# A change to a kernel

A Trainium2 kernel in raw Bass. Each change is traced through the code before it is run; then its result is given, and at the end why.

## The inputs

From the reference program:

~~~python
kernel_name = 'mk_seq_postln_d1_jaxref_r8_c23313'
_drawn_inputs = setup_inputs
def setup_inputs(seed: int=0):
    np.random.seed(seed)
    _w = jnp.asarray
    def _L0_attn_setup():
        import math
        import jax, jax.numpy as jnp
        import numpy as np
        B, C, D = (4, 256, 128)
        DQ = DV = 64
        H = 16
        key = jax.random.key(seed)
        kx, kq, kk, kv, kw = jax.random.split(key, 5)
        x = jax.random.normal(kx, (B, C, D), dtype=jnp.float32)
        Q = jax.random.normal(kq, (DQ, D, H), dtype=jnp.float32) / math.sqrt(D)
        K = jax.random.normal(kk, (DQ, D, H), dtype=jnp.float32) / math.sqrt(D)
        V = jax.random.normal(kv, (DV, D, H), dtype=jnp.float32) / math.sqrt(D)
        W = jax.random.normal(kw, (D, DV, H), dtype=jnp.float32) / math.sqrt(DV)
        return {'x': x, 'Q': Q, 'K': K, 'V': V, 'W': W}
    _L0_attn_in = _L0_attn_setup()
    def _L0_ffn_setup():
        import jax, jax.numpy as jnp
        import numpy as np
        B, T, C, H, E, K = (4, 128, 128, 512, 8, 2)
        key = jax.random.key(seed)
        ks = jax.random.split(key, 5)
        scale = 0.02
        return {'x': jax.random.normal(ks[0], (B, T, C), dtype=jnp.float32), 'Wg': jax.random.normal(ks[1], (C, E), dtype=jnp.float32) * scale, 'W1': jax.random.normal(ks[2], (E, C, H), dtype=jnp.float32) * scale, 'W3': jax.random.normal(ks[3], (E, C, H), dtype=jnp.float32) * scale, 'W2': jax.random.normal(ks[4], (E, H, C), dtype=jnp.float32) * scale}
    _L0_ffn_in = _L0_ffn_setup()
    _d = {'L0_attn_x': _L0_attn_in['x'], 'L0_attn_Q': _L0_attn_in['Q'], 'L0_attn_K': _L0_attn_in['K'], 'L0_attn_V': _L0_attn_in['V'], 'L0_attn_W': _L0_attn_in['W'], 'L0_ffn_Wg': _L0_ffn_in['Wg'], 'L0_ffn_W1': _L0_ffn_in['W1'], 'L0_ffn_W3': _L0_ffn_in['W3'], 'L0_ffn_W2': _L0_ffn_in['W2']}
    _x0 = _d['L0_attn_x']
    _d['L0_attn_x'] = jax.random.normal(jax.random.fold_in(jax.random.key(seed), 1), (32, 256, 128), dtype=_x0.dtype)
    del _x0
    return _d
def setup_inputs(seed=0):
    import zlib
    import numpy as np
    out = dict(_drawn_inputs(seed))
    spreads = {}
    factors = {'L0_attn_Q': 8.0,
     'L0_attn_K': 8.0,
     'L0_ffn_Wg': 7.786,
     'L0_ffn_W1': 6.866,
     'L0_ffn_W3': 6.826,
     'L0_ffn_W2': 6.834}
    for name, (base, spread) in spreads.items():
        noise = np.random.default_rng([zlib.crc32(name.encode()), seed]).standard_normal(out[name].shape)
        drawn = base * np.exp(spread * noise) if base else spread * noise
        out[name] = jnp.asarray(drawn.astype(out[name].dtype))
    for name, factor in factors.items():
        out[name] = (out[name] * factor).astype(out[name].dtype)
    return out
~~~

## The kernel

This version passes the check below. Parts that the changes do not touch are left out, as marked.

~~~python
from contextlib import ExitStack
import concourse.bass as bass
from concourse import mybir
F32 = mybir.dt.float32
F32R = mybir.dt.float32r
BF16 = mybir.dt.bfloat16
I32 = mybir.dt.int32
U32 = mybir.dt.uint32
ALU = mybir.AluOpType
ACT = mybir.ActivationFunctionType
AX = mybir.AxisListType
P = 128
BIG = 1.0e30
EPS = 1e-05
def wait_alone(eng, met, *waits):
    waits = [(s, c if isinstance(c, int) else eng.to_reg(c)) for s, c in waits]
    eng.wait_ge(met, 1)
    for s, c in waits:
        if not isinstance(c, int) or c > 0:
            eng.wait_ge(s, c)
def attention_phase(nc, ctx, keep, xT, x, wq, wk, wv, wz, wg, w1, w3, w2, x1_dram, slot_list):
    NB, C, D = x.shape
    N = NB * C
    E = wg.shape[1]
    F = w1.shape[2]
# ... lines 26 to 31 stand in the diff
    RAW = 8
    REGION = N
    def sb(name, shape, dt=F32):
        return ctx.enter_context(nc.sbuf_tensor(name, shape, dt))
    def sem(name):
        return ctx.enter_context(nc.semaphore(name))
# ... lines 38 to 59 stand in the diff
    veps = [sb(f"veps{i}", [P, TC]) for i in range(2)]
    rstd = [sb(f"rstd{i}", [P, TC]) for i in range(2)]
# ... lines 62 to 84 left out
    ones_b = sb("ones_b", [P, P], BF16)
    x1_cen = [sb(f"x1_cen{i}", [P, TC, D]) for i in range(2)]
# ... lines 87 to 100 stand in the diff
    xt_landed = [sem(f"xt_landed{i}") for i in range(2)]
    xr_landed = [sem(f"xr_landed{i}") for i in range(2)]
# ... lines 103 to 125 stand in the diff
    veps_done = sem("veps_done")
# ... lines 127 to 130 left out
    x1T_evac = sem("x1T_evac")
# ... lines 132 to 135 left out
    onehot_ready = sem("onehot_ready")
# ... lines 137 to 139 left out
    place_ready = sem("place_ready")
# ... lines 141 to 143 left out
    blank_ready = sem("blank_ready")
# ... lines 145 to 150 stand in the diff
    block = ctx.enter_context(nc.Block())
    def wait(eng, s, count):
# ... lines 153 to 159 stand in the diff
    class At:
        def __init__(self, i, k, first, last):
            self.i, self.k, self.first, self.last = i, k, first, last
            self.kb, self.hp = k // NP, k % NP
        def pair(self, off):
            return self.i * (2 * NP) + (self.k + off)
        def has(self, off):
            return (not self.first or self.k + off >= 0) and (not self.last or self.k + off < 2 * NP)
        def batch(self, off):
            return self.i * 2 + (self.kb + off)
        def has_batch(self, off):
            return (not self.first or self.kb + off >= 0) and (not self.last or self.kb + off < 2)
        def has_route(self, hp):
            return self.k % (2 * NP) == {7: 7, 2: NP + 2, 3: NP + 3}[hp] and not (self.first and self.k < 2 * NP)
        def trip(self):
            return self.i + (self.k // (2 * NP) - 1)
        def hp_of(self, off):
            return (self.k + off) % NP
        def par(self, off):
            return (self.k + off) % 2
        def bpar(self, off):
            return (self.kb + off) % 2
    def trips(eng, step, tail):
# ... lines 183 to 187 left out
        for k in range(2 * NP + tail):
            step(At(TRIPS - 1, k, False, True))
# ... lines 190 to 198 stand in the diff
            sp.dma_start(x_res[j][:], x[bass.ds(b, 1)].rearrange("b (t p) d -> p (b t) d", p=P)).then_inc(xr_landed[j], 16)
        def step(at):
            if at.hp != 0:
                return
            if at.has_batch(1):
                wait(sp, xt_split, at.batch(0))
                load_xT(at.batch(1), at.bpar(1))
            if at.has_batch(-1):
                wait(sp, x1_ready, at.batch(0))
                sp.dma_start(x1_dram[bass.ds(at.batch(-1), 1)].rearrange("b (t p) d -> p (b t) d", p=P),
                             x1_cur[at.bpar(-1)][:]).then_inc(x1_stored[at.bpar(-1)], 16)
            if at.has_batch(1):
                wait(sp, r_ready, at.batch(0))
                load_x(at.batch(1), at.bpar(1))
        load_xT(0, 0)
        load_x(0, 0)
        sp.dma_start(wg_sb[:], wg).then_inc(wg_landed, 16)
        trips(sp, step, 1 + NP)
        for j in range(2):
            sp.wait_ge(x1_stored[j], 16 * TRIPS)
# ... lines 219 to 238 stand in the diff
        nc.gpsimd.memset(blank[:], 0).then_inc(blank_ready, 1)
        pool.wait_ge(blank_ready, 1)
        nc.gpsimd.iota(blank[:, :, 1], pattern=[[1, rows]], base=2 * N, channel_multiplier=rows).then_inc(blank_ready, 1)
        pool.wait_ge(blank_ready, 2)
        pool.dma_start(slot_list.rearrange("(p r) w -> p r w", r=rows), blank[:]).then_inc(blank_stored, 16)
        nc.gpsimd.iota(entry[:, :, 0], pattern=[[P, GROUPS // 2], [0, 2]], base=0, channel_multiplier=1).then_inc(route_init, 1)
        nc.gpsimd.iota(entry[:, :, 1], pattern=[[P, GROUPS // 2], [N, 2]], base=0, channel_multiplier=1).then_inc(route_init, 1)
        nc.gpsimd.iota(entry_step[:], pattern=[[0, GROUPS * 2]], base=P * GROUPS // 2, channel_multiplier=0).then_inc(route_init, 1)
        nc.gpsimd.iota(desc_i[:], pattern=[[0, GROUPS // 2], [-1, E]], base=E, channel_multiplier=0).then_inc(route_init, 1)
# ... lines 248 to 258 stand in the diff
            nc.gpsimd.tensor_tensor(w_lo[m][:, e], raw_piece(n), w_hi[m][:, e].bitcast(F32), ALU.subtract).then_inc(f_ready, 1)
            if n + RAW < len(pieces):
                pool.wait_ge(f_ready, n + 1)
                load_piece(n + RAW)
        def scatter(t):
# ... lines 264 to 270 left out
            nc.gpsimd.tensor_tensor(entry[:, :, 0:2], entry[:, :, 0:2], entry_step[:], ALU.add).then_inc(entry_next, 1)
# ... lines 272 to 278 stand in the diff
            if at.first and 2 * at.k < len(pieces):
                for n in (2 * at.k, 2 * at.k + 1):
                    split_piece(n)
            if at.has_route(3):
                scatter(at.trip())
            if at.hp != 0:
                return
            if at.has_batch(1):
                split(at.batch(1), at.bpar(1), (at.i + (at.kb + 1) // 2) * 16 + 16)
            if at.has_batch(-1):
                j = at.bpar(-1)
                b = at.batch(-1)
                wait(pool, stats_done, b + 1)
                if not (at.first and at.kb < 3):
                    wait(pool, x1_stored[j], at.i * 16 + ((at.kb - 1) // 2) * 16)
                nc.gpsimd.tensor_tensor(veps[j][:], mv[j][:, :, 1], eps[:], ALU.add).then_inc(veps_done, 1)
# ... lines 295 to 297 left out
                nc.gpsimd.tensor_tensor(x1_cen[j][:], r_sb[j][:], mv[j][:, :, 0:1].to_broadcast([P, TC, D]),
                                        ALU.subtract).then_inc(cen_done, 1)
                pool.wait_ge(cen_done, b + 1)
# ... lines 301 to 371 stand in the diff
            if at.has_route(7):
# ... lines 373 to 428 stand in the diff
                    last = nc.vector.bn_stats(stats[j][:, t], r_sb[j][:, t])
                last.then_inc(bn_done, 1)
                wait_alone(dve, consts, (bn_done, b + 1))
# ... lines 432 to 438 stand in the diff
            if at.has_route(7):
                choose(at.trip())
# ... lines 441 to 466 left out
        def assign(t):
# ... lines 468 to 484 left out
            nc.vector.tensor_tensor(w[:, :, 1], w[:, :, 0], egap[:], ALU.mult).then_inc(entry_ready, 1)
            assert n[0] == STEPS
# ... lines 487 to 493 stand in the diff
    def _(pe):
        def project(at, off):
            n = at.pair(off)
            cols = slice(at.hp_of(off) * P, at.hp_of(off) * P + P)
# ... lines 498 to 504 stand in the diff
                nc.tensor.matmul(out, hi[:, cols], xT_hi[j][:], start=True, stop=False)
                nc.tensor.matmul(out, lo[:, cols], xT_hi[j][:], start=False, stop=False)
                last = nc.tensor.matmul(out, hi[:, cols], xT_lo[j][:], start=False, stop=True)
            last.then_inc(qk_done, 1)
        def scores(at):
# ... lines 510 to 530 stand in the diff
            last.then_inc(pT_done, 1)
        def values(at, off):
            n = at.pair(off)
# ... lines 534 to 624 stand in the diff
                for g in range(GROUPS):
                    last = nc.tensor.matmul(M[:, (g + 1) * E:(GROUPS + 1) * E].rearrange("p (g e) -> p g e", e=E), ones_b[:],
# ... lines 627 to 646 stand in the diff
    D = x1.shape[2]
    A = F // P
    REGION = N
    RING = 8
# ... lines 651 to 654 left out
    def sb(name, shape, dt=F32):
        return ctx.enter_context(nc.sbuf_tensor(name, shape, dt))
    def ps(name):
        return ctx.enter_context(nc.psum_tensor(name, [P, 512], F32))
    def sem(name):
        return ctx.enter_context(nc.semaphore(name))
    ident = sb("ident2", [P, P])
# ... lines 662 to 678 left out
    xg = [sb(f"xg{i}", [P, D]) for i in range(RING)]
    xg_hi = [sb(f"xg_hi{i}", [P, P], F32R) for i in range(RING)]
# ... lines 681 to 688 stand in the diff
    XT, HT, YO = ps("psXT"), ps("psHT"), ps("psYO")
    consts = sem("consts2")
# ... lines 691 to 698 left out
    up_done = sem("up_done")
# ... lines 700 to 707 stand in the diff
    block = ctx.enter_context(nc.Block())
    def wait(eng, s, value):
        if not isinstance(value, int) or value > 0:
            eng.wait_ge(s, value)
    class At:
        def __init__(self, i, k, first, last):
            self.i, self.k, self.first, self.last = i, k, first, last
        def tile(self, off):
            return self.i * RING + (self.k + off)
        def has(self, off):
            return (not self.first or self.k + off >= 0) and (not self.last or self.k + off < RING)
        def ring(self, off, n=RING):
            return (self.k + off) % n
        def use(self, off):
            return self.i + (self.k + off) // RING
# ... lines 723 to 745 left out
        nc.gpsimd.affine_select(out=ident[:], in_=ident[:], compare_op=ALU.not_equal, fill=1.0, base=0,
                                pattern=[[-1, P]], channel_multiplier=1).then_inc(consts, 1)
# ... lines 748 to 764 left out
    def _(act):
# ... lines 766 to 769 left out
        def step(at):
# ... lines 771 to 777 left out
            if at.has(-2):
                act.wait_ge(down_done, at.tile(-1))
                wait(act, y_stored, (at.tile(-2) - RING + 1) * 16)
                r = at.ring(-2)
                nc.scalar.activation(y_sb[r][:], YO[:, 0:D], ACT.Copy, scale=entry[r][:, 2:3].bitcast(F32)).then_inc(y_ready, 1)
            if at.has(-1):
# ... lines 784 to 790 stand in the diff
    @block.vector
    def _(dve):
# ... lines 793 to 822 left out
        def step(at):
            if at.has(0):
                j = at.ring(0, 2)
                dve.wait_ge(gate_done, at.tile(1))
                wait(dve, hidT_done, at.tile(-1))
# ... lines 828 to 837 stand in the diff
    @block.tensor
    def _(pe):
        def transpose_x(at, off):
            r = at.ring(off)
            pe.wait_ge(x_gathered[r], at.use(off) * 16 + 16)
            wait(pe, xT_split, at.tile(off))
# ... lines 844 to 846 left out
        def up(at):
# ... lines 848 to 850 left out
            wait(pe, hid_ready, at.tile(-1))
            for out, hi, lo in ((H1[j], w1_hi, w1_lo), (H3[j], w3_hi, w3_lo)):
                w_h, w_l = (w[:, e].rearrange("p e f -> p (e f)") for w in (hi, lo))
                nc.tensor.matmul(out[:], xg_hi[r][:], w_h, start=True, stop=False)
                nc.tensor.matmul(out[:], xg_lo[r][:], w_h, start=False, stop=False)
                last = nc.tensor.matmul(out[:], xg_hi[r][:], w_l, start=False, stop=True)
            last.then_inc(up_done, 1)
# ... lines 858 to 878 stand in the diff
                up(at)
# ... lines 880 to 890 left out
def finish_phase(nc, ctx, x1, y, out):
    NB, C, D = x1.shape
# ... lines 893 to 895 left out
    def sb(name, shape, dt=F32):
        return ctx.enter_context(nc.sbuf_tensor(name, shape, dt))
    def sem(name):
        return ctx.enter_context(nc.semaphore(name))
# ... lines 900 to 913 left out
    consts = sem("consts3")
# ... lines 915 to 924 left out
    block = ctx.enter_context(nc.Block())
# ... lines 926 to 988 left out
def program(nc, xT, x, wq, wk, wv, wz, wg, w1, w3, w2, out):
    NB, C, D = x.shape
    N = NB * C
    E, _, F = w1.shape
    x1 = nc.dram_tensor("x1", [NB, C, D], F32).ap()
    slot_list = nc.dram_tensor("slot_list", [E * N + P, 3], U32).ap()
    y = nc.dram_tensor("y", [2 * N + E * N + P, D], F32).ap()
    with ExitStack() as ctx:
# ... lines 997 to 1004 stand in the diff
            attention_phase(nc, inner, keep, xT, x, wq, wk, wv, wz, wg, w1, w3, w2, x1, slot_list)
# ... lines 1006 to 1009 left out
def kernel(**inputs):
# ... lines 1011 to 1015 left out
    lay = {
        "xT": x.transpose(0, 2, 1),
# ... lines 1018 to 1025 stand in the diff
        "w2": _np.asarray(inputs["L0_ffn_W2"]),
    }
# ... lines 1028 to 1037 left out
~~~

## The check

Each version is built for the chip and then run in the instruction-level simulator with its race detector on. The run must end, and the outputs must be finite and agree with the reference within bounds. A version can fail by a data race, a semaphore race, a deadlock, NaN or inf, wrong values, a read of memory that it has not written, or a refusal by the build. The simulator fills memory that was never written with NaN and refuses most reads of bytes that still belong to an earlier tile.

## Change 1, to the kernel above

~~~diff
--- before.py
+++ after.py
@@ -26,6 +26,7 @@
     GROUPS = 2 * (C // P) * 2
     H, HD = 16, 64
     NP = H // 2
+    UC = 8
     TC = C // P
     TRIPS = NB // 2
     SCALE = 1.0 / P
@@ -38,22 +39,19 @@
     w_raw = sb("w_raw", [P, 4, H * HD])
     wq_hi, wq_lo = sb("wq_hi", [P, H * HD], F32R), sb("wq_lo", [P, H * HD], F32R)
     wk_hi, wk_lo = sb("wk_hi", [P, H * HD], F32R), sb("wk_lo", [P, H * HD], F32R)
-    wv_hi, wv_lo = sb("wv_hi", [P, H * HD], F32R), sb("wv_lo", [P, H * HD], F32R)
-    wz_s = sb("wz_s", [P, NP, D])
+    wvz_hi, wvz_lo = sb("wvz_hi", [P, H * D], F32R), sb("wvz_lo", [P, H * D], F32R)
     xT_raw = [sb(f"xT_raw{i}", [P, C]) for i in range(2)]
     xT_hi = [sb(f"xT_hi{i}", [P, C], F32R) for i in range(2)]
     xT_lo = [sb(f"xT_lo{i}", [P, C], F32R) for i in range(2)]
     x_res = [sb(f"x_res{i}", [P, TC, D]) for i in range(2)]
-    qk_hi = [sb(f"qk_hi{i}", [P, 2 * C], F32R) for i in range(2)]
-    qk_lo = [sb(f"qk_lo{i}", [P, 2 * C], F32R) for i in range(2)]
+    qk_sb = [sb(f"qk_sb{i}", [P, 2 * C]) for i in range(2)]
     nmax = [sb(f"nmax{i}", [P, 2, 2]) for i in range(2)]
     p_sb = [sb(f"p_sb{i}", [P, 2, 384]) for i in range(2)]
     pT_sb = [sb(f"pT_sb{i}", [P, 2, 384]) for i in range(2)]
-    v_sb = [sb(f"v_sb{i}", [P, TC, H, HD + 1]) for i in range(2)]
-    rinv = [sb(f"rinv{i}", [P, TC, 2]) for i in range(2)]
-    yn = [sb(f"yn{i}", [P, TC, 2, HD]) for i in range(2)]
-    yT_sb = [sb(f"yT_sb{i}", [P, C]) for i in range(2)]
-    zT_sb = sb("zT_sb", [P, C])
+    u_sb = [sb(f"u_sb{i}", [P, TC, H * D]) for i in range(2)]
+    wv_raw, wz_raw = (u_sb[1][0:HD, t].rearrange("v (h d) -> v h d", d=D) for t in range(2))
+    rsum = [sb(f"rsum{i}", [P, 2, 2]) for i in range(2)]
+    rinv = [sb(f"rinv{i}", [P, 2, 2]) for i in range(2)]
     r_sb = [sb(f"r_sb{i}", [P, TC, D]) for i in range(2)]
     stats = [sb(f"stats{i}", [P, TC, 6]) for i in range(2)]
     mv = [sb(f"mv{i}", [P, TC, 2]) for i in range(2)]
@@ -87,14 +85,14 @@
     neghalf = sb("neghalf", [P, TC])
     eps = sb("eps", [P, TC])
     ident = sb("ident", [P, P])
-    ident_b = sb("ident_b", [P, P], BF16)
-    mask = sb("mask", [P, 2, P], BF16)
+    mask = sb("mask", [P, 2 * P])
     S = [ctx.enter_context(nc.psum_tensor(f"psS{i}", [P, 2, 512], F32)) for i in range(2)]
     QK = ctx.enter_context(nc.psum_tensor("psQK", [P, 512], F32))
-    Y = ctx.enter_context(nc.psum_tensor("psY", [P, 512], F32))
-    Z = ctx.enter_context(nc.psum_tensor("psZ", [P, 512], F32))
+    Z = [ctx.enter_context(nc.psum_tensor(f"psZ{i}", [P, 512], F32)) for i in range(2)]
     M = ctx.enter_context(nc.psum_tensor("psM", [P, 512], F32))
+    WVZ = [S[n // 2][:, n % 2] for n in range(4)]
     w_landed = sem("w_landed")
+    wvz_landed = sem("wvz_landed")
     w_hi_done = sem("w_hi_done")
     w_ready = sem("w_ready")
     consts = sem("consts")
@@ -103,23 +101,19 @@
     xt_hi_done = sem("xt_hi_done")
     xt_split = sem("xt_split")
     qk_done = sem("qk_done")
-    qk_hi_done = sem("qk_hi_done")
-    qk_split = sem("qk_split")
+    qk_evac = sem("qk_evac")
     scores_done = sem("scores_done")
     max_done = sem("max_done")
     p_ready = sem("p_ready")
     pT_done = sem("pT_done")
     pT_evac = sem("pT_evac")
-    y_done = sem("y_done")
     rinv_done = sem("rinv_done")
-    y_norm = sem("y_norm")
-    yT_done = sem("yT_done")
-    yT_evac = sem("yT_evac")
+    p_scaled = sem("p_scaled")
     z_step = sem("z_step")
-    z_evac = sem("z_evac")
-    v_done = sem("v_done")
-    v_evac = sem("v_evac")
-    zb_done = sem("zb_done")
+    wvz_done = sem("wvz_done")
+    wvz_hi_done = sem("wvz_hi_done")
+    u_done = sem("u_done")
+    u_evac = sem("u_evac")
     r_ready = sem("r_ready")
     bn_done = sem("bn_done")
     stats_done = sem("stats_done")
@@ -145,6 +139,7 @@
     blank_stored = sem("blank_stored")
     route_init = sem("route_init")
     f_landed = [sem(f"f_landed{i}") for i in range(RAW)]
+    w2_landed = sem("w2_landed")
     f_hi_done = sem("f_hi_done")
     f_ready = sem("f_ready")
     x1_stored = [sem(f"x1_stored{i}") for i in range(2)]
@@ -153,7 +148,7 @@
         if not isinstance(count, int) or count > 0:
             eng.wait_ge(s, count)
     w_hi, w_lo, count = keep["w_hi"], keep["w_lo"], keep["count"]
-    pieces = [(m, e) for m in range(3) for e in range(E)]
+    pieces = [(m, e) for m in range(2) for e in range(E)]
     def raw_piece(n):
         n %= RAW
         return w_raw[:, n // 2, (n % 2) * F:(n % 2 + 1) * F]
@@ -190,9 +185,10 @@
     DRAIN = NP + 4
     @block.sync
     def _(sp):
-        for n, w in enumerate((wq, wk, wv)):
+        for n, w in enumerate((wq, wk)):
             sp.dma_start(w_raw[:, n], w).then_inc(w_landed, 16)
-        sp.dma_start(w_raw[:, 3].rearrange("p (n d) -> p n d", d=D), wz.rearrange("(n p) d -> p n d", p=P)).then_inc(w_landed, 16)
+        for dst, w in ((wv_raw, wv), (wz_raw, wz)):
+            sp.dma_start(dst, w).then_inc(wvz_landed, 16)
         def load_xT(b, j):
             sp.dma_start(xT_raw[j][:], xT[bass.ds(b, 1)].rearrange("b p c -> p (b c)")).then_inc(xt_landed[j], 16)
         def load_x(b, j):
@@ -219,20 +215,16 @@
     @block.gpsimd
     def _(pool):
         nc.gpsimd.memset(ident[:], 0.0).then_inc(consts, 1)
-        nc.gpsimd.memset(ident_b[:], 0.0).then_inc(consts, 1)
         nc.gpsimd.memset(mask[:], 0.0).then_inc(consts, 1)
         nc.gpsimd.memset(tri[:], 1.0).then_inc(consts, 1)
         nc.gpsimd.memset(ones_b[:], 1.0).then_inc(consts, 1)
         nc.gpsimd.memset(neghalf[:], -0.5).then_inc(consts, 1)
         nc.gpsimd.memset(eps[:], EPS).then_inc(consts, 1)
-        for j in range(2):
-            nc.gpsimd.memset(v_sb[j][:, :, :, HD:HD + 1], 1.0).then_inc(consts, 1)
-        pool.wait_ge(consts, 9)
-        for m in (ident, ident_b):
-            nc.gpsimd.affine_select(out=m[:], in_=m[:], compare_op=ALU.not_equal, fill=1.0, base=0,
-                                    pattern=[[-1, P]], channel_multiplier=1).then_inc(consts, 1)
-        nc.gpsimd.affine_select(out=mask[:], in_=mask[:], compare_op=ALU.is_ge, fill=BIG, base=0,
-                                pattern=[[0, 2], [-1, P]], channel_multiplier=1).then_inc(consts, 1)
+        pool.wait_ge(consts, 6)
+        nc.gpsimd.affine_select(out=ident[:], in_=ident[:], compare_op=ALU.not_equal, fill=1.0, base=0,
+                                pattern=[[-1, P]], channel_multiplier=1).then_inc(consts, 1)
+        nc.gpsimd.affine_select(out=mask[:, P:], in_=mask[:, P:], compare_op=ALU.is_ge, fill=BIG, base=0,
+                                pattern=[[-1, P]], channel_multiplier=1).then_inc(consts, 1)
         nc.gpsimd.affine_select(out=tri[:], in_=tri[:], compare_op=ALU.is_gt, fill=0.0, base=0,
                                 pattern=[[1, P]], channel_multiplier=-1).then_inc(consts, 1)
         rows = slot_list.shape[0] // P
@@ -248,11 +240,7 @@
         nc.gpsimd.iota(region_i[:], pattern=[[REGION, E]], base=0, channel_multiplier=0).then_inc(route_init, 1)
         def load_piece(n):
             m, e = pieces[n]
-            src = (w1[e], w3[e], w2[e].rearrange("(a p) c -> p a c", p=P))[m]
-            dst = raw_piece(n)
-            if m == 2:
-                dst = dst.rearrange("p (a c) -> p a c", c=D)
-            pool.dma_start(dst, src).then_inc(f_landed[n % RAW], 16)
+            pool.dma_start(raw_piece(n), (w1, w3)[m][e]).then_inc(f_landed[n % RAW], 16)
         def split_piece(n):
             m, e = pieces[n]
             pool.wait_ge(f_hi_done, n + 1)
@@ -272,7 +260,7 @@
         def split(b, j, n_trip):
             pool.wait_ge(xt_landed[j], n_trip)
             wait(pool, qk_done, (b - 1) * NP)
-            wait(pool, v_done, (b - 1) * 4)
+            wait(pool, u_done, (b - 1) * UC)
             pool.wait_ge(xt_hi_done, b + 1)
             nc.gpsimd.tensor_tensor(xT_lo[j][:], xT_raw[j][:], xT_hi[j][:].bitcast(F32), ALU.subtract).then_inc(xt_split, 1)
         def step(at):
@@ -301,71 +289,57 @@
                 nc.gpsimd.tensor_tensor(x1_cur[j][:], x1_cen[j][:], rstd[j][:].unsqueeze(2).to_broadcast([P, TC, D]),
                                         ALU.mult).then_inc(x1_ready, 1)
         split(0, 0, 16)
-        pool.wait_ge(w_ready, 4)
+        pool.wait_ge(w_ready, 2)
         for n in range(RAW):
             load_piece(n)
+        for e in range(E):
+            pool.dma_start(keep["w2"][:, e].rearrange("p (a c) -> p a c", c=D),
+                           w2[e].rearrange("(a p) c -> p a c", p=P)).then_inc(w2_landed, 16)
         pool.wait_ge(blank_stored, 16)
+        pool.wait_ge(w2_landed, 16 * E)
         trips(pool, step, DRAIN)
     @block.scalar
     def _(act):
-        act.wait_ge(w_landed, 64)
-        for n, (hi, s) in enumerate(((wq_hi, -SCALE), (wk_hi, 1.0), (wv_hi, 1.0))):
+        act.wait_ge(w_landed, 32)
+        for n, (hi, s) in enumerate(((wq_hi, -SCALE), (wk_hi, 1.0))):
             nc.scalar.activation(hi[:], w_raw[:, n], ACT.Copy, scale=s).then_inc(w_hi_done, 1)
-        nc.scalar.activation(wz_s[:].rearrange("p n d -> p (n d)"), w_raw[:, 3], ACT.Copy, scale=1.0 / H).then_inc(w_ready, 1)
-        def qk_high(at, off):
+        def qk_copy(at, off):
             n = at.pair(off)
-            j = at.par(off)
             act.wait_ge(qk_done, n + 1)
             wait(act, scores_done, n - 1)
-            nc.scalar.activation(qk_hi[j][:], QK[:], ACT.Copy).then_inc(qk_hi_done, 1)
+            nc.scalar.activation(qk_sb[at.par(off)][:], QK[:], ACT.Copy).then_inc(qk_evac, 1)
         def xt_high(b, j, n_trip):
             act.wait_ge(xt_landed[j], n_trip)
             wait(act, qk_done, (b - 1) * NP)
-            wait(act, v_done, (b - 1) * 4)
+            wait(act, u_done, (b - 1) * UC)
             nc.scalar.activation(xT_hi[j][:], xT_raw[j][:], ACT.Copy).then_inc(xt_hi_done, 1)
-        def v_copy(b, j, c):
-            act.wait_ge(v_done, b * 4 + c + 1)
+        def u_copy(b, j, c):
+            act.wait_ge(u_done, b * UC + (c + 1))
             if c == 0:
-                wait(act, y_done, (b - 1) * NP)
-            t, half = c // 2, c % 2
-            nc.scalar.activation(v_sb[j][:, t, half * 8:half * 8 + 8, 0:HD],
-                                 M[:].rearrange("p (h v) -> p h v", v=HD), ACT.Copy).then_inc(v_evac, 1)
+                wait(act, z_step, (b - 1) * NP)
+            t, quarter = c % 2, c // 2
+            nc.scalar.activation(u_sb[j][:, t, quarter * 512:quarter * 512 + 512], M[:], ACT.Copy).then_inc(u_evac, 1)
         def step(at):
-            if at.has(-3):
-                n = at.pair(-3)
-                act.wait_ge(yT_done, n + 1)
-                wait(act, z_step, n - 1)
-                nc.scalar.activation(yT_sb[at.par(-3)][:], Y[:, 0:C], ACT.Copy).then_inc(yT_evac, 1)
-            if at.has(1):
-                qk_high(at, 1)
             if at.has(0):
                 n = at.pair(0)
                 j = at.par(0)
-                act.wait_ge(max_done, n + 1)
                 wait(act, pT_done, n - 1)
+                wait(act, rinv_done, n - 1)
                 for h in range(2):
-                    nc.scalar.activation(p_sb[j][:, h, 0:256], S[j][:, h, 0:256], ACT.Exp, bias=nmax[j][:, h, 0:1], scale=-1.0)
-                    last = nc.scalar.activation(p_sb[j][:, h, 256:384], S[j][:, h, 256:384], ACT.Exp,
-                                                bias=nmax[j][:, h, 1:2], scale=-1.0)
-                last.then_inc(p_ready, 1)
+                    for c, (o, w) in enumerate(((0, 256), (256, 128))):
+                        act.wait_ge(max_done, n * 4 + (h * 2 + c + 1))
+                        nc.scalar.activation(p_sb[j][:, h, o:o + w], S[j][:, h, o:o + w], ACT.Exp, bias=nmax[j][:, h, c:c + 1],
+                                             scale=-1.0, accum_out=rsum[j][:, h, c:c + 1]).then_inc(p_ready, 1)
+            if at.has(1):
+                qk_copy(at, 1)
             if at.hp == 2 and at.has_batch(1):
                 xt_high(at.batch(1), at.bpar(1), (at.i + (at.kb + 1) // 2) * 16 + 16)
-            if at.hp == 0 and at.has_batch(0):
-                v_copy(at.batch(0), at.bpar(0), 2)
-            if at.hp == 1 and at.has_batch(0):
-                v_copy(at.batch(0), at.bpar(0), 3)
-            if at.hp == 2 and at.has_batch(-1):
-                act.wait_ge(z_step, at.batch(0) * NP)
-                wait(act, zb_done, at.batch(-1))
-                nc.scalar.activation(zT_sb[:], Z[:, 0:C], ACT.Copy).then_inc(z_evac, 1)
             if at.first and 2 * at.k < len(pieces):
                 for n in (2 * at.k, 2 * at.k + 1):
                     m, e = pieces[n]
                     act.wait_ge(f_landed[n % RAW], n // RAW * 16 + 16)
                     nc.scalar.activation(w_hi[m][:, e], raw_piece(n), ACT.Copy).then_inc(f_hi_done, 1)
-            if at.hp == 4 and at.has_batch(1):
-                v_copy(at.batch(1), at.bpar(1), 0)
-            if at.hp == 5 and at.has_batch(-1):
+            if at.hp == 4 and at.has_batch(-1):
                 act.wait_ge(x1T_done, at.batch(0))
                 wait(act, logits_done, at.batch(-1))
                 nc.scalar.activation(x1T_sb[:], M[:, 0:C], ACT.Copy).then_inc(x1T_evac, 1)
@@ -373,56 +347,56 @@
                 act.wait_ge(gap_ready, at.trip() + 1)
                 wait(act, entry_ready, at.trip())
                 nc.scalar.activation(egap[:], gap[:], ACT.Exp).then_inc(egap_ready, 1)
-            if at.hp == 7 and at.has_batch(1):
-                v_copy(at.batch(1), at.bpar(1), 1)
+            if at.has_batch(1):
+                u_copy(at.batch(1), at.bpar(1), at.hp)
         xt_high(0, 0, 16)
-        qk_high(At(0, 0, True, False), 0)
-        v_copy(0, 0, 0)
-        v_copy(0, 0, 1)
+        qk_copy(At(0, 0, True, False), 0)
+        act.wait_ge(wvz_done, 1)
+        for q in range(4):
+            cols = slice(q * 512, q * 512 + 512)
+            nc.scalar.activation(wvz_hi[:, cols], WVZ[q], ACT.Copy, scale=1.0 / H).then_inc(wvz_hi_done, 1)
+        for c in range(UC):
+            u_copy(0, 0, c)
         trips(act, step, DRAIN)
     @block.vector
     def _(dve):
-        for n, (hi, lo, s) in enumerate(((wq_hi, wq_lo, -SCALE), (wk_hi, wk_lo, 1.0), (wv_hi, wv_lo, 1.0))):
+        for n, (hi, lo, s) in enumerate(((wq_hi, wq_lo, -SCALE), (wk_hi, wk_lo, 1.0))):
             dve.wait_ge(w_hi_done, n + 1)
             nc.vector.scalar_tensor_tensor(out=lo[:], in0=w_raw[:, n], scalar=s, in1=hi[:].bitcast(F32),
                                            op0=ALU.mult, op1=ALU.subtract).then_inc(w_ready, 1)
-        def qk_low(at, off):
-            n = at.pair(off)
-            j = at.par(off)
-            dve.wait_ge(qk_hi_done, n + 1)
-            nc.vector.tensor_tensor(qk_lo[j][:], QK[:], qk_hi[j][:].bitcast(F32), ALU.subtract).then_inc(qk_split, 1)
         def step(at):
             if at.has(0):
                 n = at.pair(0)
                 j = at.par(0)
-                dve.wait_ge(scores_done, n + 1)
-                wait(dve, p_ready, n - 1)
-                nc.vector.tensor_reduce(nmax[j][:, :, 0], S[j][:, :, 0:256], AX.X, ALU.min)
-                nc.vector.tensor_reduce(nmax[j][:, :, 1], S[j][:, :, 256:384], AX.X, ALU.min).then_inc(max_done, 1)
-            if at.has(1):
-                qk_low(at, 1)
+                wait_alone(dve, consts, (scores_done, n + 1), (p_ready, (n - 1) * 4))
+                for h in range(2):
+                    for c, (o, w) in enumerate(((0, 256), (256, 128))):
+                        s_ap = S[j][:, h, o:o + w]
+                        nc.vector.tensor_tensor_reduce(out=s_ap, in0=s_ap, in1=mask[:, 2 * P - w:], scale=1.0, scalar=3.0e38,
+                                                       op0=ALU.add, op1=ALU.min, accum_out=nmax[j][:, h, c:c + 1]).then_inc(max_done, 1)
             if at.has(-1):
                 n = at.pair(-1)
                 j = at.par(-1)
                 dve.wait_ge(pT_done, n + 1)
-                wait(dve, y_done, n - 1)
+                wait(dve, z_step, n - 1)
                 nc.vector.tensor_copy(pT_sb[j][:], S[j][:, :, 0:384]).then_inc(pT_evac, 1)
-            if at.has(-2):
-                n = at.pair(-2)
-                j = at.par(-2)
-                y = Y[:, 0:TC * 2 * (HD + 1)].rearrange("p (t h v) -> p t h v", t=TC, v=HD + 1)
-                dve.wait_ge(y_done, n + 1)
-                nc.vector.reciprocal(rinv[j][:], y[:, :, :, HD]).then_inc(rinv_done, 1)
+            if at.has(0):
+                n = at.pair(0)
+                j = at.par(0)
+                dve.wait_ge(p_ready, n * 4 + 4)
+                nc.vector.reciprocal(rinv[j][:], rsum[j][:]).then_inc(rinv_done, 1)
                 dve.wait_ge(rinv_done, n + 1)
-                wait(dve, yT_done, n - 1)
-                nc.vector.tensor_tensor(yn[j][:], y[:, :, :, 0:HD], rinv[j][:].unsqueeze(3).to_broadcast([P, TC, 2, HD]),
-                                        ALU.mult).then_inc(y_norm, 1)
-            if at.hp == 3 and at.has_batch(-1):
+                for h in range(2):
+                    for c, (o, w) in enumerate(((0, 256), (256, 128))):
+                        p = p_sb[j][:, h, o:o + w]
+                        last = nc.vector.tensor_scalar(p, p, rinv[j][:, h, c:c + 1], None, ALU.mult)
+                last.then_inc(p_scaled, 1)
+            if at.hp == 2 and at.has_batch(-1):
                 b, j = at.batch(-1), at.bpar(-1)
-                dve.wait_ge(zb_done, b + 1)
+                dve.wait_ge(z_step, at.batch(0) * NP)
                 dve.wait_ge(xr_landed[j], (at.i + (at.kb - 1) // 2) * 16 + 16)
                 wait(dve, x1_ready, b - 1)
-                nc.vector.tensor_tensor(r_sb[j][:], M[:, 0:TC * D].rearrange("p (t d) -> p t d", t=TC), x_res[j][:],
+                nc.vector.tensor_tensor(r_sb[j][:], Z[j][:, 0:TC * D].rearrange("p (t d) -> p t d", t=TC), x_res[j][:],
                                         ALU.add).then_inc(r_ready, 1)
                 dve.wait_ge(r_ready, b + 1)
                 for t in range(TC):
@@ -432,7 +406,7 @@
                 for t in range(TC):
                     last = nc.vector.bn_aggr(mv[j][:, t], stats[j][:, t])
                 last.then_inc(stats_done, 1)
-            if at.hp == 6 and at.has_batch(-1):
+            if at.hp == 5 and at.has_batch(-1):
                 jt = at.bpar(-1) * TC
                 dve.wait_ge(logits_done, at.batch(0))
                 nc.vector.tensor_copy(lg[:, jt:jt + TC], M[:, 0:TC * E].rearrange("p (t e) -> p t e", e=E)).then_inc(lg_ready, 1)
@@ -487,7 +461,11 @@
         dve.wait_ge(route_init, 5)
         nc.vector.tensor_copy(desc[:], desc_i[:]).then_inc(route_init, 1)
         nc.vector.tensor_copy(count[:], region_i[:]).then_inc(route_init, 1)
-        qk_low(At(0, 0, True, False), 0)
+        for q in range(4):
+            cols = slice(q * 512, q * 512 + 512)
+            dve.wait_ge(wvz_hi_done, q + 1)
+            nc.vector.scalar_tensor_tensor(out=wvz_lo[:, cols], in0=WVZ[q], scalar=1.0 / H, in1=wvz_hi[:, cols].bitcast(F32),
+                                           op0=ALU.mult, op1=ALU.subtract).then_inc(w_ready, 1)
         dve.wait_ge(route_init, 7)
         trips(dve, step, DRAIN)
     @block.tensor
@@ -498,7 +476,7 @@
             b_off = (at.k + off) // NP - at.kb
             if at.hp_of(off) == 0:
                 pe.wait_ge(xt_split, at.batch(b_off) + 1)
-            wait(pe, qk_split, n)
+            wait(pe, qk_evac, n)
             j = at.bpar(b_off)
             for o, hi, lo in ((0, wq_hi, wq_lo), (C, wk_hi, wk_lo)):
                 out = QK[:, o:o + C]
@@ -510,21 +488,16 @@
             n = at.pair(0)
             j = at.par(0)
             wait(pe, pT_evac, n - 1)
-            for h in range(2):
-                nc.tensor.matmul(S[j][:, h, 128:384], ident_b[:], mask[:].rearrange("p a c -> p (a c)"),
-                                 start=True, stop=False, skip_group_check=True)
-            pe.wait_ge(qk_split, n + 1)
-            for a, (q, k) in enumerate(((qk_hi, qk_hi), (qk_lo, qk_hi), (qk_hi, qk_lo))):
-                for o, q0, nk in ((0, P, 2 * P), (2 * P, 0, P)):
-                    for h in range(2):
-                        r = slice(h * HD, h * HD + HD)
-                        last = nc.tensor.matmul(S[j][:, h, o:o + nk], q[j][r, q0:q0 + P], k[j][r, C:C + nk],
-                                                start=False, stop=(a == 2), skip_group_check=True)
+            pe.wait_ge(qk_evac, n + 1)
+            for o, q0, nk in ((0, P, 2 * P), (2 * P, 0, P)):
+                for h in range(2):
+                    r = slice(h * HD, h * HD + HD)
+                    last = nc.tensor.matmul(S[j][:, h, o:o + nk], qk_sb[j][r, q0:q0 + P], qk_sb[j][r, C:C + nk], start=True, stop=True)
             last.then_inc(scores_done, 1)
         def transpose_p(at, off):
             n = at.pair(off)
             j = at.par(off)
-            pe.wait_ge(p_ready, n + 1)
+            pe.wait_ge(p_scaled, n + 1)
             for h in range(2):
                 for c in range(3):
                     last = nc.tensor.transpose(S[j][:, h, c * P:c * P + P], p_sb[j][:, h, c * P:c * P + P], ident[:])
@@ -534,91 +507,57 @@
             j = at.par(off)
             hp = at.hp_of(off)
             b_off = (at.k + off) // NP - at.kb
+            b = at.batch(b_off)
             jb = at.bpar(b_off)
+            wait_u = hp % 2 == 0
+            if wait_u:
+                pe.wait_ge(u_evac, b * UC + (hp + 2))
             if hp == 0:
-                pe.wait_ge(v_evac, at.batch(b_off) * 4 + 4)
+                wait(pe, r_ready, b - 1)
             pe.wait_ge(pT_evac, n + 1)
-            wait(pe, yT_evac, n)
-            for t in range(TC):
-                for h in range(2):
-                    o = Y[:, (t * 2 + h) * (HD + 1):(t * 2 + h + 1) * (HD + 1)]
-                    if t == 0:
-                        last = nc.tensor.matmul(o, pT_sb[j][:, h, 256:384], v_sb[jb][:, 0, 2 * hp + h, :], start=True, stop=True)
-                    else:
-                        nc.tensor.matmul(o, pT_sb[j][:, h, 0:128], v_sb[jb][:, 0, 2 * hp + h, :], start=True, stop=False)
-                        last = nc.tensor.matmul(o, pT_sb[j][:, h, 128:256], v_sb[jb][:, 1, 2 * hp + h, :], start=False, stop=True)
-            last.then_inc(y_done, 1)
-        def transpose_y(at, off):
-            n = at.pair(off)
-            j = at.par(off)
-            pe.wait_ge(y_norm, n + 1)
-            for t in range(TC):
-                last = nc.tensor.transpose(Y[:, t * P:t * P + P], yn[j][:, t].rearrange("p h v -> p (h v)"), ident[:])
-            last.then_inc(yT_done, 1)
-        def output(at, off):
-            n = at.pair(off)
-            hp = at.hp_of(off)
-            pe.wait_ge(yT_evac, n + 1)
-            if hp == 0:
-                b_off = (at.k + off) // NP - at.kb
-                wait(pe, z_evac, at.batch(b_off))
-            nc.tensor.matmul(Z[:, 0:C], wz_s[:, hp], yT_sb[at.par(off)][:], start=(hp == 0), stop=(hp == NP - 1)).then_inc(z_step, 1)
-        def v_chunk(b, j, c, free_sem, free_count):
-            wait(pe, free_sem, free_count)
+            for h in range(2):
+                cols = slice((2 * hp + h) * D, (2 * hp + h + 1) * D)
+                for t, block, tu in ((0, 2, 0), (1, 0, 0), (1, 1, 1)):
+                    last = nc.tensor.matmul(Z[jb][:, t * D:t * D + D], pT_sb[j][:, h, block * P:block * P + P],
+                                            u_sb[jb][:, tu, cols], start=(hp == 0 and h == 0 and t == 0),
+                                            stop=(hp == NP - 1 and h == 1), skip_group_check=True)
+            last.then_inc(z_step, 1)
+        def u_chunk(b, j, c):
+            wait(pe, u_evac, b * UC + c)
             pe.wait_ge(xt_split, b + 1)
-            t, half = c // 2, c % 2
-            cols = slice(half * 512, half * 512 + 512)
+            t, quarter = c % 2, c // 2
+            cols = slice(quarter * 512, quarter * 512 + 512)
             rows = slice(t * P, t * P + P)
-            nc.tensor.matmul(M[:], xT_hi[j][:, rows], wv_hi[:, cols], start=True, stop=False)
-            nc.tensor.matmul(M[:], xT_lo[j][:, rows], wv_hi[:, cols], start=False, stop=False)
-            nc.tensor.matmul(M[:], xT_hi[j][:, rows], wv_lo[:, cols], start=False, stop=True).then_inc(v_done, 1)
+            nc.tensor.matmul(M[:], xT_hi[j][:, rows], wvz_hi[:, cols], start=True, stop=False)
+            nc.tensor.matmul(M[:], xT_lo[j][:, rows], wvz_hi[:, cols], start=False, stop=False)
+            nc.tensor.matmul(M[:], xT_hi[j][:, rows], wvz_lo[:, cols], start=False, stop=True).then_inc(u_done, 1)
         def step(at):
             if at.has(0):
                 scores(at)
-            if at.has(-3):
-                transpose_y(at, -3)
             if at.has(1):
                 project(at, 1)
-            if at.has(-2):
-                values(at, -2)
-            if at.has(-1):
-                transpose_p(at, -1)
-            if at.has(-3):
-                output(at, -3)
             b, hp = at.batch(0), at.hp
-            if hp == 0 and at.has_batch(0):
-                v_chunk(b, at.bpar(0), 2, v_evac, b * 4 + 2)
-            if hp == 1 and at.has_batch(0):
-                v_chunk(b, at.bpar(0), 3, v_evac, b * 4 + 3)
-            if hp == 3 and at.has_batch(-1):
-                pe.wait_ge(z_evac, b)
-                if at.has_batch(0):
-                    pe.wait_ge(v_evac, b * 4 + 4)
-                if at.kb % 2 == 1 and not at.first:
-                    pe.wait_ge(place_ready, at.trip() + 1)
-                for t in range(TC):
-                    last = nc.tensor.transpose(M[:, t * P:t * P + P], zT_sb[:, t * P:t * P + P], ident[:])
-                last.then_inc(zb_done, 1)
-            if hp == 4 and at.has_batch(1):
-                v_chunk(at.batch(1), at.bpar(1), 0, r_ready, b)
-            if hp == 5 and at.has_batch(-1):
+            def m_free():
+                if at.has_batch(1):
+                    pe.wait_ge(u_evac, at.batch(1) * UC + hp)
+                elif at.has_batch(0):
+                    pe.wait_ge(u_evac, at.batch(1) * UC)
+            if hp == 4 and at.has_batch(-1):
                 pe.wait_ge(x1_ready, b)
+                m_free()
                 j = at.bpar(-1)
-                if at.has_batch(1):
-                    pe.wait_ge(v_evac, b * 4 + 5)
                 for t in range(TC):
                     last = nc.tensor.transpose(M[:, t * P:t * P + P], x1_cur[j][:, t], ident[:])
                 last.then_inc(x1T_done, 1)
-            if hp == 6 and at.has_batch(-1):
+            if hp == 5 and at.has_batch(-1):
                 pe.wait_ge(x1T_evac, b)
+                m_free()
                 for t in range(TC):
                     last = nc.tensor.matmul(M[:, t * E:t * E + E], x1T_sb[:, t * P:t * P + P], wg_sb[:], start=True, stop=True)
                 last.then_inc(logits_done, 1)
             if at.has_route(2):
-                t = at.trip()
-                pe.wait_ge(onehot_ready, t + 1)
-                if at.has_batch(0):
-                    pe.wait_ge(v_evac, b * 4 + 4)
+                pe.wait_ge(onehot_ready, at.trip() + 1)
+                m_free()
                 oh = onehot_b[:].rearrange("p t c e -> p (t c) e")
                 nc.tensor.matmul(M[:, 0:GROUPS * E], tri[:], oh.rearrange("p g e -> p (g e)"), start=True, stop=False,
                                  skip_group_check=True)
@@ -627,20 +566,34 @@
                                             oh[:, g:g + 1].to_broadcast([P, GROUPS - g, E]), start=False,
                                             stop=(g == GROUPS - 1), skip_group_check=True)
                 last.then_inc(prefix_done, 1)
-            if hp == 7 and at.has_batch(1):
-                if at.has_batch(-1):
+            if at.has(-1):
+                transpose_p(at, -1)
+            if at.has(-2):
+                values(at, -2)
+            if at.has_batch(1):
+                if hp == 4 and at.has_batch(-1):
+                    pe.wait_ge(x1T_evac, b)
+                if hp == 5 and at.has_batch(-1):
                     pe.wait_ge(lg_ready, b)
-                v_chunk(at.batch(1), at.bpar(1), 1, v_evac, b * 4 + 5)
-        pe.wait_ge(consts, 13)
-        pe.wait_ge(w_ready, 4)
+                if at.has_route(2):
+                    pe.wait_ge(place_ready, at.trip() + 1)
+                u_chunk(at.batch(1), at.bpar(1), hp)
+        pe.wait_ge(consts, 9)
+        pe.wait_ge(wvz_landed, 32)
+        for h in range(H):
+            last = nc.tensor.matmul(WVZ[h // 4][:, h % 4 * D:h % 4 * D + D], wv_raw[:, h], wz_raw[:, h], start=True, stop=True)
+        last.then_inc(wvz_done, 1)
+        pe.wait_ge(w_ready, 2)
         pe.wait_ge(wg_landed, 16)
         project(At(0, 0, True, False), 0)
-        v_chunk(0, 0, 0, v_evac, 0)
-        v_chunk(0, 0, 1, v_evac, 1)
+        pe.wait_ge(w_ready, 6)
+        for c in range(UC):
+            u_chunk(0, 0, c)
         trips(pe, step, DRAIN)
 def experts_phase(nc, ctx, keep, x1, slot_list, y):
-    w1_hi, w3_hi, w2_hi = keep["w_hi"]
-    w1_lo, w3_lo, w2_lo = keep["w_lo"]
+    w1_hi, w3_hi = keep["w_hi"]
+    w1_lo, w3_lo = keep["w_lo"]
+    w2 = keep["w2"]
     count = keep["count"]
     E, F = w1_hi.shape[1:]
     N = x1.shape[0] * x1.shape[1]
@@ -681,8 +634,7 @@
     xg_lo = [sb(f"xg_lo{i}", [P, P], F32R) for i in range(RING)]
     gate = [sb(f"gate{i}", [P, F]) for i in range(2)]
     hid = [sb(f"hid{i}", [P, F]) for i in range(2)]
-    hidT_hi = [sb(f"hidT_hi{i}", [P, F], F32R) for i in range(2)]
-    hidT_lo = [sb(f"hidT_lo{i}", [P, F], F32R) for i in range(2)]
+    hidT_sb = [sb(f"hidT_sb{i}", [P, F]) for i in range(2)]
     y_sb = [sb(f"y_sb{i}", [P, D]) for i in range(RING)]
     H1 = [ps(f"psH1{i}") for i in range(2)]
     H3 = [ps(f"psH3{i}") for i in range(2)]
@@ -700,8 +652,7 @@
     gate_done = sem("gate_done")
     hid_ready = sem("hid_ready")
     hidT_done = sem("hidT_done")
-    hidT_hi_done = sem("hidT_hi_done")
-    hidT_split = sem("hidT_split")
+    hidT_evac = sem("hidT_evac")
     down_done = sem("down_done")
     y_ready = sem("y_ready")
     y_stored = sem("y_stored")
@@ -784,7 +735,7 @@
                 j = at.ring(-1, 2)
                 act.wait_ge(hidT_done, at.tile(0))
                 wait(act, down_done, at.tile(-2))
-                nc.scalar.activation(hidT_hi[j][:], HT[:], ACT.Copy).then_inc(hidT_hi_done, 1)
+                nc.scalar.activation(hidT_sb[j][:], HT[:], ACT.Copy).then_inc(hidT_evac, 1)
         for n in range(2):
             x_high(At(0, n, True, False), 0)
         trips(act, step)
@@ -828,10 +779,6 @@
                 nc.vector.tensor_tensor(hid[j][:], H3[j][:], gate[j][:], ALU.mult).then_inc(hid_ready, 1)
             if at.has(2):
                 x_low(at, 2)
-            if at.has(-1):
-                j = at.ring(-1, 2)
-                dve.wait_ge(hidT_hi_done, at.tile(0))
-                nc.vector.tensor_tensor(hidT_lo[j][:], HT[:], hidT_hi[j][:].bitcast(F32), ALU.subtract).then_inc(hidT_split, 1)
         for k in range(2):
             x_low(At(0, k, True, False), 0)
         trips(dve, step)
@@ -858,21 +805,19 @@
         def transpose_hid(at, off):
             j = at.ring(off, 2)
             pe.wait_ge(hid_ready, at.tile(off + 1))
-            wait(pe, hidT_split, at.tile(off))
+            wait(pe, hidT_evac, at.tile(off))
             for a in range(A):
                 last = nc.tensor.transpose(HT[:, a * P:a * P + P], hid[j][:, a * P:a * P + P], ident[:])
             last.then_inc(hidT_done, 1)
         def down(at, off):
             j = at.ring(off, 2)
             e = bass.ds(expert(at, off), 1)
-            pe.wait_ge(hidT_split, at.tile(off + 1))
+            pe.wait_ge(hidT_evac, at.tile(off + 1))
             wait(pe, y_ready, at.tile(off))
-            w_h, w_l = (w[:, e].rearrange("p e f -> p (e f)") for w in (w2_hi, w2_lo))
+            w = w2[:, e].rearrange("p e f -> p (e f)")
             for a in range(A):
-                rows, cols = slice(a * P, a * P + P), slice(a * D, a * D + D)
-                nc.tensor.matmul(YO[:, 0:D], hidT_hi[j][:, rows], w_h[:, cols], start=(a == 0), stop=False)
-                nc.tensor.matmul(YO[:, 0:D], hidT_lo[j][:, rows], w_h[:, cols], start=False, stop=False)
-                last = nc.tensor.matmul(YO[:, 0:D], hidT_hi[j][:, rows], w_l[:, cols], start=False, stop=(a == A - 1))
+                last = nc.tensor.matmul(YO[:, 0:D], hidT_sb[j][:, a * P:a * P + P], w[:, a * D:a * D + D],
+                                        start=(a == 0), stop=(a == A - 1))
             last.then_inc(down_done, 1)
         def step(at):
             if at.has(0):
@@ -997,8 +942,9 @@
         def sb(name, shape, dt=F32):
             return ctx.enter_context(nc.sbuf_tensor(name, shape, dt))
         keep = {
-            "w_hi": [sb(f"f{n}_hi", [P, E, F], F32R) for n in range(3)],
-            "w_lo": [sb(f"f{n}_lo", [P, E, F], F32R) for n in range(3)],
+            "w_hi": [sb(f"f{n}_hi", [P, E, F], F32R) for n in range(2)],
+            "w_lo": [sb(f"f{n}_lo", [P, E, F], F32R) for n in range(2)],
+            "w2": sb("f2", [P, E, F]),
             "count": sb("count", [P, E]),
         }
         with ExitStack() as inner:
@@ -1018,8 +964,8 @@
         "x": x,
         "wq": _np.asarray(inputs["L0_attn_Q"]).transpose(1, 2, 0).reshape(128, 1024),
         "wk": _np.asarray(inputs["L0_attn_K"]).transpose(1, 2, 0).reshape(128, 1024),
-        "wv": _np.asarray(inputs["L0_attn_V"]).transpose(1, 2, 0).reshape(128, 1024),
-        "wz": _np.asarray(inputs["L0_attn_W"]).transpose(2, 1, 0).reshape(1024, 128),
+        "wv": _np.asarray(inputs["L0_attn_V"]).transpose(0, 2, 1),
+        "wz": _np.asarray(inputs["L0_attn_W"]).transpose(1, 2, 0),
         "wg": _np.asarray(inputs["L0_ffn_Wg"]),
         "w1": _np.asarray(inputs["L0_ffn_W1"]),
         "w3": _np.asarray(inputs["L0_ffn_W3"]),
~~~

### Trace

1. Hunks in diff order:
- `UC = 8`: chunk count of the new U product.
- SBUF: `wvz_hi/lo` replace `wv_*` and `wz_s`; `qk_sb` replaces the split pair; `u_sb` [P,2,2048] twice replaces `v_sb`; `wv_raw`, `wz_raw` alias `u_sb[1]`; `rsum` is added; `yn`, `yT_sb`, `zT_sb` go.
- Constants and PSUM: F32 `mask`, no `ident_b`; `Y` goes, `Z` becomes two banks; `WVZ` aliases S.
- Semaphores renamed or added: `qk_evac`, `p_scaled`, `wvz_*`, `u_done`, `u_evac`, `w2_landed`.
- `pieces` shrink to w1 and w3; w2 goes straight into `keep["w2"]`.
- SP loads wq, wk, then wv and wz; Pool has 6 memsets and 3 selects; `split` waits on `u_done`.
- ACT: `u_copy` in every step, exp in four pieces with `accum_out`, `xt_high` left at hp 2.
- DVE: four `tensor_tensor_reduce` in place, reciprocal and scaling of p, residual from Z.
- PE: fp32 scores, direct values into Z, `u_chunk` in every step, new order.
- Experts: fp32 hidden and down product, `hidT_evac`.
- `keep` and host layouts change.

2. Space. `keep` loses one 16 KiB tile. Attention gains 32 KiB (u) and 16 KiB (wvz), and loses 16.25 (v), 8 (wv), 4 (wz_s), 4 (qk), and about 5 (yn, yT, zT). That is about +11 against -16, so the total does not grow. PSUM is 4 (S) + 1 (QK) + 2 (Z) + 1 (M) = 8 banks. Both fit.

3. Layouts. wv is (64,16,128) as [v,h,d_in] and wz is (64,16,128) as [v,h,d_out]. The product over v of `wv_raw[:, h]` and `wz_raw[:, h]` is [d_in,d_out], 128 columns, four heads per bank. PE waits `wvz_landed` 32, the full count of both DMAs. `u_sb[1]` is next written by `u_copy(1, 1, 0)`, after ACT waited `wvz_done` 1. The alias is ordered.

4. Constants. The memsets give 6, the selects 3, and PE waits `consts` 9. DVE itself waits only `consts` 1 before reading `mask`, but it also waits `scores_done` n+1, which PE raises after its 9. Closed by `pe.wait_ge(consts, 9)`.

5. Mask. `mask[:, 2 * P - w:]` is all 256 columns for w=256 (zeros, then the diagonal) and the diagonal half for w=128. Scores carry -1/128, so the minimum plus `scale=-1.0` gives exp(min - S), zero at BIG. Each reduce has one PSUM input and an F32 output, which is legal.

6. p buffers. For pair n, ACT waits `pT_done` n-1 and `rinv_done` n-1, so pair n-2 has released `p_sb[j]` and `rsum[j]`. DVE waits `p_ready` 4(n-1) before rewriting `nmax[j]`. Counts agree: four increments per pair on each of `max_done` and `p_ready`.

7. Do ACT and DVE meet in one bank of S? ACT waits `max_done` n*4+1 for h=0, c=0 and then reads `S[j][:, 0, 0:256]`. DVE, after that same increment, goes on to c=1 at `S[j][:, 0, 256:384]`, which is the same 2 KiB bank and the same partitions. Nothing orders the two. The Trainium skill's PSUM page says ScalarE and VectorE accesses to one bank and quadrant at the same time collide even on disjoint columns. The bytes are disjoint, so a byte-wise detector would be silent; a bank-wise one could report it. This stays a real hazard.

8. Z accumulation. Only hp=0, h=0, t=0 has `start`. It clears the whole bank's bits, so the first t=1 write overwrites and the rest add. Blocks 2, 0 and 1 pair with u tiles 0, 0 and 1, as the causal layout needs. Reuse of Z[jb] waits `r_ready` b-1. Values of batch kb-1 finish in PE step 8kb+1, before DVE's hp 2 read in program terms, and that read waits `z_step` kb*8.

9. U prologue. ACT runs `xt_high(0, 0, 16)`, so `xt_hi_done` = 1. Pool's `split(0, 0, 16)` gives `xt_split` = 1. PE runs `u_chunk(0, 0, c)` for c = 0..7, each needing `xt_split` 1 and `u_evac` c. ACT copies them: `u_done` = 8, `u_evac` = 8. `w_ready` reaches 2 from wq and wk and 6 from the four wvz parts. All of it completes.

10. First trip, k=0. Batch(0)=0 and batch(1)=1. PE does scores(0) and project pair 1 (`qk_evac` 1 is present), then `u_chunk(1, 1, 0)`, whose waits are `wait(pe, u_evac, b * UC + c)` = 8, met, and `pe.wait_ge(xt_split, b + 1)` = 2.
Who raises `xt_split` to 2? Pool's k=0 step calls `split(1, 1, 16)`, which contains `pool.wait_ge(xt_hi_done, b + 1)` = 2. The second `xt_hi_done` comes from `xt_high(1, ...)`, issued by ACT only under `if at.hp == 2 and at.has_batch(1)`, so in ACT step k=2.

11. Can ACT reach k=2? In step k=0 it does the four exps, `qk_copy(at, 1)`, two weight pieces, and then `if at.has_batch(1): u_copy(at.batch(1), at.bpar(1), at.hp)`. For b=1, c=0 this is `act.wait_ge(u_done, b * UC + (c + 1))` = 9. `u_done` is 8, and the ninth increment is on the `u_chunk(1, 1, 0)` of step 10. The cycle: ACT k=0 needs `u_done` 9 from PE; PE needs `xt_split` 2 from Pool; Pool needs `xt_hi_done` 2 from ACT k=2. ACT runs its stream in order, so the cycle cannot open.

12. Could another increment break it? `xt_hi_done` is raised only in `xt_high`, whose calls are the prologue for batch 0 and the hp 2 branch. `u_done` is raised only in `u_chunk`, and all eight prologue chunks are counted. `has_batch(1)` is true at k=0 of the first trip because `last` is false there. The removed code asked for the next batch's first `v_chunk` at hp 4, after `xt_high` at hp 2; now the first chunk is at hp 0. A middle trip has the same shape: batch kb+1, chunk 0, needs `xt_split` kb+2 while ACT stands at hp 0.

13. Remaining places. In experts, `hidT_evac` counts like `hidT_split`: transpose waits tile(off), down waits tile(off+1), and ACT waits `down_done` before reusing `hidT_sb[j]`. `keep["w2"]` is complete on Pool before its steps through `w2_landed` 16*E. No count is off there; the phase is not reached.

14. Weighing. The cycle through `u_done` 9, `xt_split` 2 and `xt_hi_done` 2 exists on every schedule and stops the kernel in its first step. The shared-bank access of step 7 comes slightly earlier in time, but it depends on timing and on bank-level detection. The forecast is a hang in the first trip, with a bank conflict as the next possibility.

Verdict before the run: it deadlocks (chance of passing: 3 in 100).

### Result

The version failed with a data race.

~~~text
PsumBankConflict: PSUM bank conflict (core 0): Activation READ(psS0) and the earlier DVE WRITE(psS0) both use PSUM bank 0, partitions 0-31, and nothing orders them: the earlier instruction is DVE instruction #11 and engine Activation is only synchronized with DVE instructions through #10.
Prior Instruction I-1571 : DVE TENSOR_TENSOR_REDUCE_ADD_MIN out=[dt.float32@psS0_set+256:[[1024, 128], [1, 128]], dt.float32@nmax0_set+1:[[4, 128], [1, 1]]] in=[dt.float32@psS0_set+256:[[1024, 128], [1, 128]], dt.float32@mask_set+128:[[256, 128], [1, 128]], 300000000000000000000000000000000000000, 1] isa_opcode=174 verify=True op_name=TENSOR_TENSOR_REDUCE_ADD_MIN rd1_en=True subdim=0 shape=CustomDveShape.TTSS imm2=0.0 row=1 perf_max=0 stateful=False 
Current Instruction I-516 : ACT Activation wait:S[max_done]>=1 out=[dt.float32@p_sb0_set:[[768, 128], [1, 256]], dt.float32@rsum0_set:[[4, 128], [1, 1]]] in=[dt.float32@psS0_set:[[1024, 128], [1, 256]], dt.float32@nmax0_set:[[4, 128], [1, 1]], -1, 0] func=ActivationFunctionType.Exp  update:S[p_ready]++1
~~~

## Trying a fix

Step 7 found it: Activation I-516 waits only `max_done` 1, while DVE instruction #11, I-1571, writes columns 256 onward of psS0 bank 0. ACT must wait for both reduces of a bank. The patch also mends the cycle of steps 10 and 11.

~~~diff
--- before.py
+++ after.py
@@ -328,10 +328,10 @@
                 for h in range(2):
                     for c, (o, w) in enumerate(((0, 256), (256, 128))):
-                        act.wait_ge(max_done, n * 4 + (h * 2 + c + 1))
+                        act.wait_ge(max_done, n * 4 + (h * 2 + 2))
                         nc.scalar.activation(p_sb[j][:, h, o:o + w], S[j][:, h, o:o + w], ACT.Exp, bias=nmax[j][:, h, c:c + 1],
                                              scale=-1.0, accum_out=rsum[j][:, h, c:c + 1]).then_inc(p_ready, 1)
             if at.has(1):
                 qk_copy(at, 1)
-            if at.hp == 2 and at.has_batch(1):
+            if at.hp == 0 and at.has_batch(1):
                 xt_high(at.batch(1), at.bpar(1), (at.i + (at.kb + 1) // 2) * 16 + 16)
             if at.first and 2 * at.k < len(pieces):
~~~

`max_done` n*4+2 and n*4+4 close banks h=0 and h=1 before ACT reads them. Moving `xt_high` to hp 0 puts it before `u_copy`, so `xt_split` 2 and `u_done` 9 follow; its reuse counts kb*NP and kb*UC are already met there. The main remaining risk is `place_ready`, whose increment stands in left-out lines, together with later faults hidden by the first. No space or total count changes, so a pass is more likely than not. Chance of passing: 77 in 100.

The patched version passed the check.

The pass confirms that the patched version ends without a conflict in the simulator; it was not run on a chip. The `max_done` edit cures the collision and gives up the overlap of a head's first exp with its second reduce. The `xt_high` edit opens the traced cycle by the printed code, but no run tested either edit alone. Apart from the overlap of a head's first exp with its second reduce, nothing the change set out to do is lost, and no other printed place needs mending.

## Why change 1 failed

The deciding rule is stated by the message and by the Trainium skill's PSUM page: two engines must be ordered per bank and quadrant, whatever the columns. The kernel before the change incremented `max_done` once, on the second of its two reduces, which ordered ACT behind both.

The second fault, which no run showed, falls under another rule: an engine that runs its stream in order must not wait for work whose input it issues only later. Before the change `xt_high` at hp 2 stood ahead of the next batch's first `v_copy` at hp 4.

By the same skill page a chip is at risk too: overlapping accesses raise `PSUM_COLLISION`, and colliding reads mostly return wrong data (not run).

The trace in hindsight. Step 7 named exactly the reported pair. The error is in step 14, which ranked it below the hang because it "depends on timing and on bank-level detection". The result reports the PSUM bank conflict as a data race, and the message shows the detector judging by missing order, so no timing was needed. Step 14 even noted that the access comes earlier. The code fixes that: in ACT's first step the exps stand before `u_copy(at.batch(1), at.bpar(1), at.hp)`, where the cycle would close, and the prologue completes, as step 9 traced.

The cycle of steps 10 to 12 holds by the printed code, though no run reached it. The patched version does not have it: `xt_high` for batch(1) now stands in the same ACT step as that batch's first `u_copy`, and ahead of it.

To carry over. When one completion count per PSUM tile is split into a count per column range, check whether the consumer on another engine can start while the producer still works in the same bank and quadrant. Rank such an unordered pair by its place in program order against any later deadlock.
